# A change to a kernel

A Trainium2 kernel in raw Bass. Each change is traced through the code before it is run; then its result is given, and at the end why.

## The inputs

The reference program's inputs, by name, type and shape:

~~~text
L0_attn_x: float32 [2, 1024, 128]
L0_attn_Wq: float32 [512, 128]
L0_attn_Wk: float32 [512, 128]
L0_attn_Wv: float32 [1024, 128]
L0_attn_Wa: float32 [1024, 128]
L0_attn_ba: float32 [1024]
L0_attn_Wb: float32 [8, 128]
L0_attn_bb: float32 [8]
L0_attn_Wg: float32 [1024, 128]
L0_attn_Wo: float32 [128, 1024]
L0_attn_qc_w: float32 [512, 1, 4]
L0_attn_qc_b: float32 [512]
L0_attn_kc_w: float32 [512, 1, 4]
L0_attn_kc_b: float32 [512]
L0_attn_vc_w: float32 [1024, 1, 4]
L0_attn_vc_b: float32 [1024]
L0_attn_ln_w: float32 [128]
L0_attn_ln_b: float32 [128]
L0_ffn_router_w: float32 [8, 128]
L0_ffn_w1: float32 [128, 1536]
L0_ffn_w2: float32 [1536, 128]
L1_attn_w_kv_down: float32 [128, 128]
L1_attn_w_kv_up: float32 [128, 2048]
L1_attn_w_q: float32 [128, 1024]
L1_attn_w_out: float32 [1024, 128]
L1_ffn_W_router: float32 [128, 8]
L1_ffn_b_router: float32 [8]
L1_ffn_W1: float32 [8, 128, 512]
L1_ffn_b1: float32 [8, 512]
L1_ffn_W2: float32 [8, 512, 128]
L1_ffn_b2: float32 [8, 128]
~~~

## The kernel

This version passes the check below. Parts that the changes do not touch are left out, as marked.

~~~python
from contextlib import ExitStack
import concourse.bass as bass
from concourse import mybir
F32 = mybir.dt.float32
BF16 = mybir.dt.bfloat16
ALU = mybir.AluOpType
ACT = mybir.ActivationFunctionType
AX = mybir.AxisListType
P = 128
B, T, C = 2, 1024, 128
NT = B * T // P
H, DK, DV, TAPS = 8, 64, 128, 4
G = H * DK // P
TS = 64
NS = T // TS
CH = 16
NC = TS // CH
BK = 4
NB = CH // BK
EPS = 1e-5
LOOK = TAPS - 1
class Ring:
    def __init__(self, slots, by_vector):
        self.slots, self.by_vector = slots, by_vector
        self.names = [name for part in slots for name in part]
        self.order = list(dict.fromkeys(name.split(".")[0] for name in self.names))
    def done(self, f, item):
        return f * len(self.order) + self.order.index(item) + 1
    def kept(self, count):
        filled = [self.order[k % len(self.order)] for k in range(count)]
        vector = filled[-1] in self.by_vector
        return vector, sum((item in self.by_vector) == vector for item in filled)
class Chain:
    def __init__(self, engine, semaphore):
        self.engine, self.semaphore, self.count = engine, semaphore, 0
    def step(self, instruction):
        self.count += 1
        instruction.then_inc(self.semaphore, 1)
        self.engine.wait_ge(self.semaphore, self.count)
# ... lines 40 to 46 left out
def make_constants(nc, pool, made, cst):
    ch = Chain(pool, made)
# ... lines 49 to 51 left out
        ch.step(nc.gpsimd.memset(cst[name][:, :], value))
        ch.step(select(out=cst[name][:, :], in_=cst[name][:, :], pattern=[[-1, P]], compare_op=ALU.is_equal,
                       fill=fill, base=0, channel_multiplier=1))
# ... lines 55 to 63 stand in the diff
            rows = slice(BK * H * i, BK * H * (i + 1))
            v = cst["head_masks"][rows, part, :].rearrange("p (i h s) -> p i h s", i=NB, h=H)
            ch.step(select(out=v, in_=v, pattern=[[0, NB], [-BK, H], [0, BK]], compare_op=ALU.is_ge, fill=0.0,
# ... lines 67 to 79 left out
        ch.step(select(out=v, in_=v, pattern=[[-2 * BK, G]], compare_op=ALU.is_ge, fill=0.0, base=0,
                       channel_multiplier=1))
        ch.step(select(out=v, in_=v, pattern=[[2 * BK, G]], compare_op=ALU.is_ge, fill=0.0, base=2 * BK - 1,
                       channel_multiplier=-1))
    ch.step(nc.gpsimd.memset(cst["above_diag"][:, :], 0.0))
    ch.step(select(out=cst["above_diag"][:, :], in_=cst["above_diag"][:, :], pattern=[[-1, P]],
                   compare_op=ALU.is_ge, fill=-1e30, base=0, channel_multiplier=1))
    ch.step(nc.gpsimd.memset(cst["lower"][:, :, :], 1.0))
    ch.step(select(out=cst["lower"][:, :, :], in_=cst["lower"][:, :, :], pattern=[[1, NE], [-1, NE]],
                   compare_op=ALU.is_gt, fill=0.0, base=0, channel_multiplier=0))
    ch.step(nc.gpsimd.memset(cst["ident16"][:, :], 1.0))
    ch.step(select(out=cst["ident16"][:, :], in_=cst["ident16"][:, :], pattern=[[-1, P]],
                   compare_op=ALU.is_equal, fill=0.0, base=0, channel_multiplier=1))
def delta_attention(nc, cst, ps, d, res):
    with ExitStack() as ctx:
        def sb(name, shape, dt=F32):
            return ctx.enter_context(nc.sbuf_tensor(name, shape, dt))
        def sem(name):
            return ctx.enter_context(nc.semaphore(name))
        HB = H * B
        DS = 3
# ... lines 101 to 108 stand in the diff
        wb = sb("wb", [P, H])
# ... lines 110 to 116 stand in the diff
        kq = sb("kq", [P, 2, B, NC, 2, NB, G, 2, BK])
        mt = sb("mt", [P, 2, HB * NBLK, BK, BK])
        load_x, load_w, load_b, cst_made = sem("a_load_x"), sem("a_load_w"), sem("a_load_b"), sem("a_cst_made")
        load_tap = [sem(f"a_load_tap{j}") for j in range(TAPS)]
        with ExitStack() as once:
            wraw = once.enter_context(nc.sbuf_tensor("wraw", [P, 2 * G * P + H * DV], F32))
            wtap = once.enter_context(nc.sbuf_tensor("wtap", [P, TAPS, 2 * G * P + H * DV], F32))
            with nc.Block() as block:
                @block.sync
                def _(sp):
                    for lo, hi, name in ((0, G * P, "WqT"), (G * P, 2 * G * P, "WkT"), (2 * G * P, 2 * G * P + H * DV, "WvT")):
                        sp.dma_start(wraw[:, lo:hi], d[name]).then_inc(load_x, 16)
# ... lines 129 to 135 stand in the diff
                    for dst, src in ((wa[:, :], d["WaT"]), (wg[:, :], d["WgT"]), (conv_b[:, :], d["conv_b"]),
                                     (ln_w[:, :], d["ln_w"]), (ln_b[:, :], d["ln_b"]), (res[:, 1:, :], d["x_tok"])):
                        sp.dma_start(dst, src).then_inc(load_w, 16)
                    sp.wait_ge(load_w, 16 * 8)
# ... lines 140 to 146 stand in the diff
                def _(dve):
                    nc.vector.memset(state[:, :, :, :], 0.0)
                    nc.vector.memset(kq[:, :, :, :, :, :, :, :, :].rearrange("p f b c q i g h s -> p (f b c q i g h s)"), 0.0)
                    nc.vector.memset(mt[:, :, :, :, :], 0.0)
                    dve.wait_ge(load_x, 16 * 3)
                    for j in range(TAPS):
                        dve.wait_ge(load_tap[j], 16)
                        nc.vector.tensor_tensor(taps[:, j, :], wraw[:, :], wtap[:, j, :], ALU.mult)
# ... lines 155 to 161 stand in the diff
        th = sb("th", [P, H, B, TS])
        ex = sb("ex", [P, H, B, TS])
        di = sb("di", [P, 3, HB * NC, CH])
        rr = sb("rr", [P, H, B, TS])
        near = sb("near", [P, G, B, NBLK, 6])
        gn = sb("gn", [P, H, B, NBLK, 6])
# ... lines 168 to 176 left out
        wt = sb("wt", [P, B, P])
        o = vd
# ... lines 179 to 188 stand in the diff
        z_ready, w_ready, wt_ready, wt_kept = two("z_ready"), two("w_ready"), two("wt_ready"), two("wt_kept")
        p_ready, s_ready, s_back, o_ready, o_kept = (two("p_ready"), two("s_ready"), two("s_back"), two("o_ready"),
                                                     two("o_kept"))
        decay_in = [[sem(f"a_decay_in{b}{k}") for k in range(DS)] for b in range(B)]
        dve_chain, pool_chain = sem("a_dve_chain"), sem("a_pool_chain")
        every = list(S.values()) + [dve_chain, pool_chain] + decay_in[0] + decay_in[1]
# ... lines 195 to 216 stand in the diff
            return NC * f + (j + 1) // 2, 1 - j % 2
        def pe_item(pe, ring, f, nx, name, at_next, at_last):
            item, _, half = name.partition(".")
            r = ring.done(f, item)
            out = bank(ring, f, item)
            if r > len(BANKS) and half != "1":
                vector, count = ring.kept(r - len(BANKS))
# ... lines 224 to 235 stand in the diff
                    pe.wait_ge(S["copied"], 16 * (cc // NC))
# ... lines 237 to 276 stand in the diff
                    t = 2 * int(j) + u
                    if kind in "qkv":
                        t += {"q": 0, "k": G, "v": 2 * G}[kind]
                        for tap in range(TAPS):
                            mm = pe.matmul(part, lhsT=taps[:, tap, t * P:(t + 1) * P],
# ... lines 282 to 295 stand in the diff
            if item in PRODUCTS:
                cc, b = product_of(f, int(item[-1]))
# ... lines 298 to 300 left out
                nc.scalar.copy(kt[:, n % 2, :], out[:, 2 * P:3 * P]).then_inc(S["kt_made"], 1)
                return
# ... lines 303 to 311 stand in the diff
                last_one = nc.scalar.copy(ends[:, :], out[0:HB * NC, 0:P])
            elif kind == "g":
                if j == "0":
                    act.wait_ge(S["gated"], 2 * f + 2)
                part = gate[:, int(j) * HALF:(int(j) + 1) * HALF]
                last_one = run(part, out, ACT.Tanh, scale=0.5)
            elif kind == "c":
# ... lines 319 to 328 stand in the diff
                if item == "a0" and f >= 1:
                    act.wait_ge(S["m_done"], f)
                for u in range(2):
                    part = out[:, u * N:(u + 1) * N].rearrange("p (b t) -> p b t", b=B)
                    t = 2 * int(j) + u
                    if kind == "q":
                        last_one = run(qk[:, t, :, :], part, ACT.Silu, bias=conv_b[:, t:t + 1])
                    elif kind == "k":
# ... lines 337 to 344 stand in the diff
            last_one.then_inc(S["ring_act"], 1)
        flat = lambda x: x[:, :, :, :].rearrange("p h b t -> p (h b t)")
        def wait_kept(engine, ring, f, item):
            vector, count = ring.kept(ring.done(f, item))
            engine.wait_ge(S["ring_dve" if vector else "ring_act"], count)
        def dve_piece(dve, ch, ring, f, nx, q, at_last):
# ... lines 351 to 358 stand in the diff
                if f:
# ... lines 360 to 369 stand in the diff
            if q in decay_steps:
                decays_piece(dve, ch, ring, f, nx, *decay_steps[q])
# ... lines 372 to 377 left out
        def decays_piece(dve, ch, ring, f, nx, step, half):
# ... lines 379 to 381 left out
            if step == 0:
                wait_kept(dve, ring, f, "a3" if half else "a1")
# ... lines 384 to 386 left out
            if step == 1:
                ch.step(stt(out=D, in0=t, scalar=1.0, in1=inv, op0=ALU.add, op1=ALU.mult))
            if step == 2:
# ... lines 390 to 396 stand in the diff
            blocks = slice(0, HB * NBLK) if half == 2 else slice(half * HB * NBLK // 2, (half + 1) * HB * NBLK // 2)
            R = rr[:, :, :, :].rearrange("p h b (n i) -> p (h b n) i", i=BK)[:, blocks]
            NN = gn[:, :, :, :, :].rearrange("p h b n e -> p (h b n) e")[:, blocks]
# ... lines 400 to 406 stand in the diff
            if step == 1:
                ch.step(tt(NN[:, :, 3:5], NN[:, :, 3:5], R[:, :, 2:4], ALU.mult))
# ... lines 409 to 426 left out
            if step == 11:
                stt(out=M[:, :, 12:13], in0=t1[:, :, 0:1], scalar=-1.0, in1=t1[:, :, 1:2], op0=ALU.mult,
                    op1=ALU.subtract).then_inc(S["m_done"], 1)
        def act_diagonal(act, f, nx, half):
            blocks = slice(half * HB * NBLK // 2, (half + 1) * HB * NBLK // 2)
            act.wait_ge(S["r_made"], 2 * f + half + 1)
            R = rr[:, :, :, :].rearrange("p h b (n i) -> p (h b n) i", i=BK)[:, blocks]
# ... lines 434 to 440 stand in the diff
            pool.wait_ge(S["d_done"], f + 1)
            heads = slice(half * H // 2, (half + 1) * H // 2)
            inv = di[:, 1, half * HB * NC // 2:(half + 1) * HB * NC // 2, :]
            vv = vd[:, nx, heads, :, :].rearrange("p h b (c t) -> p (h b c) t", t=CH)
            nc.gpsimd.tensor_tensor(vv[:, :, 1:CH], vv[:, :, 1:CH], inv[:, :, 0:CH - 1], ALU.mult).then_inc(S["prepared"], 1)
        def pool_prepare(pool, ring, f, nx, part, after=None):
# ... lines 447 to 453 stand in the diff
                    nc.gpsimd.tensor_tensor(nn[:, :, lo:hi], kk[:, :, dist:BK], kk[:, :, 0:BK - dist], ALU.mult).then_inc(
                        S["near_done"], 1)
                return
            h = part
            wait_kept(pool, ring, f, "q1")
            pool.wait_ge(S["near_done"], 3 * (f + 1))
            if after:
                pool.wait_ge(*after)
            rows = slice(DK * h, DK * h + DK)
            for i in range(2):
                for g in range(G):
                    src = qk[rows, g + (0 if i else G), :, :].rearrange("p b (c i s) -> p (b c) i s", i=NB, s=BK)
                    dst = kq[rows, nx, :, :, i, :, g, h, :].rearrange("p b c i s -> p (b c) i s")
                    nc.gpsimd.tensor_copy(dst, src).then_inc(S["copied"], 1)
            pool.wait_ge(S["copied"], 16 * f + 8 * (h + 1))
        def scan(ch, multiply, f, nx):
# ... lines 470 to 473 left out
                if t < CH - 1:
                    ch.step(step)
# ... lines 476 to 483 stand in the diff
            n = B * cc + b
            if cc >= 2:
                pool.wait_ge(p_ready[b], cc - 1)
            nc.gpsimd.tensor_tensor(kfull[:, n % 4, :, :], kt[:, n % 2, :].unsqueeze(1).to_broadcast([P, G, P]),
                                    cst["pair_rows"][:, :].unsqueeze(2).to_broadcast([P, G, P]), ALU.mult).then_inc(
                S["k_kept"], 1)
        def dve_masks(n, products, kept):
            nc.vector.tensor_tensor(gq[:, n % 4, :, :], products[:, 0:2 * P].rearrange("p (q r) -> p q r", q=2),
                                    cst["head_masks"][:, :, :], ALU.mult).then_inc(kept, 1)
# ... lines 493 to 498 stand in the diff
            for b in range(B):
                if cc >= DS:
                    sp.wait_ge(s_ready[b], cc - DS + 1)
                for h in range(2):
                    sp.dma_start(decay[DK * h:DK * h + DK, cc % DS, b, :, :], rows[h, b, c].partition_broadcast(DK)).then_inc(
                        decay_in[b][cc % DS], 16)
        first_products = ps[:, 2, :]
        with nc.Block() as block:
            @block.tensor
            def _(pe):
                for b in range(B):
                    pe.matmul(ps[:, 4 + b, :], lhsT=cst["ident"][:, :], rhs=state[:, b, :, :].rearrange("p g v -> p (g v)"),
                              start=True, stop=True, skip_group_check=True)
                for item in only_pre.names:
                    pe_item(pe, only_pre, 0, 0, item, 0, 0)
                pe.wait_ge(S["copied"], 16)
                keys = kq[:, 0, 0, 0, :, :, :, :, :].rearrange("p q i g h s -> p (q i g h s)")
                pe.matmul(first_products[:, 0:2 * P], lhsT=keys[:, 0:P], rhs=keys, start=True, stop=True, skip_group_check=True)
# ... lines 517 to 522 stand in the diff
            def _(act):
                for item in only_pre.order:
                    act_item(act, only_pre, 0, 0, item)
                for half in range(2):
                    act_diagonal(act, 0, 0, half)
                act.wait_ge(w_ready[0], 1)
                nc.scalar.copy(kt[:, 0, :], first_products[:, 2 * P:3 * P]).then_inc(wt_kept[0], 1)
            @block.gpsimd
            def _(pool):
                nc.gpsimd.memset(o[:, 1, :, :, :], 0.0)
                nc.gpsimd.memset(w[:, :, :, :, :], 0.0)
# ... lines 534 to 540 stand in the diff
                for half in range(2):
                    pool_values(pool, only_pre, 0, 0, half)
                pool.wait_ge(wt_kept[0], 1)
                pool_keys(pool, 0, 0)
            @block.vector
            def _(dve):
                ch = Chain(dve, dve_chain)
                for q in range(32):
                    dve_piece(dve, ch, only_pre, 0, 0, q, 0)
                    if q == 19:
                        scan(ch, nc.vector.tensor_tensor, 0, 0)
                dve.wait_ge(z_ready[0], 1)
                dve_masks(0, first_products, w_ready[0])
# ... lines 554 to 558 left out
        with nc.Block() as block:
            @block.tensor
            def _(pe):
                halves_of_v = (slice(0, DV // 2), slice(DV // 2, DV))
                def start(cc, b):
# ... lines 564 to 569 left out
                    pe.matmul(z_of(b), lhsT=cst["ident"][:, :], rhs=vdc[:, c], start=True, stop=False,
                              skip_group_check=True)
# ... lines 572 to 574 left out
                    for g in range(G):
                        for half in halves_of_v:
                            mm = pe.matmul(zo[half, :, g, :], lhsT=state[:, b, g, half],
                                           rhs=kq[:, f % 2, b, c, :, :, g, :, :].rearrange("p q i h s -> p (q i) (h s)"),
                                           start=False, stop=(g == G - 1), skip_group_check=True)
                    mm.then_inc(z_ready[b], 1)
# ... lines 581 to 588 left out
                def take_off(cc, b, i):
# ... lines 590 to 595 left out
                    pe.matmul(ps[:, b, cols], lhsT=wt[:, b, :], rhs=gq[:, n % 4, 0, cols], start=False, stop=True,
                              skip_group_check=True).then_inc(z_ready[b], 1)
                def finish(cc, b):
                    n = B * cc + b
                    pe.wait_ge(wt_kept[b], NB * (cc + 1))
                    pe.matmul(ps[:, b, P:2 * P], lhsT=wt[:, b, :], rhs=gq[:, n % 4, 1, :], start=False, stop=True,
                              skip_group_check=True).then_inc(o_ready[b], 1)
# ... lines 603 to 606 left out
                    for g in range(G):
                        mm = pe.matmul(ps[:, 4 + b, g * P:(g + 1) * P], lhsT=kfull[:, n % 4, g, :], rhs=wt[:, b, :],
                                       start=False, stop=True, skip_group_check=True)
                    mm.then_inc(p_ready[b], 1)
# ... lines 611 to 637 left out
            def _(sp):
                for cc in range(NC * NS):
                    f, c = cc // NC, cc % NC
                    if f and c == 0:
# ... lines 642 to 647 stand in the diff
                for cc, x, f, j in halves:
                    nx = 1 - f % 2
# ... lines 650 to 654 left out
                    if j == 1:
                        pool_prepare(pool, both, f, nx, "near")
# ... lines 657 to 665 stand in the diff
            @block.scalar
            def _(act):
                def keep(cc, b, i):
# ... lines 669 to 671 left out
                    rows = slice(BK * H * i, BK * H * (i + 1))
                    nc.scalar.copy(wt[rows, b, :], ps[rows, 2, 0:P]).then_inc(wt_kept[b], 1)
                def put_back(cc, b):
                    act.wait_ge(s_ready[b], cc + 1)
                    nc.scalar.copy(ps[:, 4 + b, :].rearrange("p (g v) -> p g v", g=G), state[:, b, :, :]).then_inc(s_back[b], 1)
# ... lines 677 to 700 left out
            def _(dve):
# ... lines 702 to 721 left out
                def update(cc, b):
                    dve.wait_ge(p_ready[b], cc + 1)
                    dve.wait_ge(decay_in[b][cc % DS], 32 * (cc // DS + 1))
                    nc.vector.tensor_tensor(state[:, b, :, :], ps[:, 4 + b, :].rearrange("p (g v) -> p g v", g=G),
                                            decay[:, cc % DS, b, :, :], ALU.mult).then_inc(s_ready[b], 1)
# ... lines 727 to 754 left out
        with nc.Block() as block:
            @block.tensor
            def _(pe):
                for item in only_post.names:
                    pe_item(pe, only_post, 0, 1, item, 0, NS - 1)
                for item in only_post.slots[0]:
                    pe_item(pe, only_post, 1, 1, item, 0, NS - 1)
            @block.scalar
            def _(act):
                act_norm(act, only_post, 0)
# ... lines 765 to 775 stand in the diff
                for f in range(2):
                    for q in range(32):
                        dve_piece(dve, ch, only_post, f, 1, q, NS - 2 + f)
def layer_norm(nc, ctx, cst, ps, res, xT, name, loads=(), arrived=(), out=None):
    GT = 4
    groups = range(NT // GT)
    with ExitStack() as own:
        def sb(n, shape, dt=F32):
            return own.enter_context(nc.sbuf_tensor(f"{name}_{n}", shape, dt))
        total, mean, var, std = (sb(n, [P, NT]) for n in ("total", "mean", "var", "std"))
        sq = sb("sq", [P, NT, C])
        centred, squared, summed, rooted, done, turned, stored, chain = (
# ... lines 788 to 792 left out
        with nc.Block() as block:
            @block.sync
            def _(sp):
                for semaphore, pairs in loads:
                    for dst, src in pairs:
                        sp.dma_start(dst, src).then_inc(semaphore, 16)
                for semaphore, transfers in arrived:
                    sp.wait_ge(semaphore, 16 * transfers)
                if out is not None:
                    for g in groups:
                        sp.wait_ge(done, g + 1)
                        sp.dma_start(of(out, g), of(res, g)).then_inc(stored, 16)
                    sp.wait_ge(stored, 16 * len(groups))
            @block.vector
            def _(dve):
# ... lines 808 to 813 left out
                for g in groups:
                    dve.wait_ge(squared, g + 1)
                    nc.vector.tensor_reduce(of(var, g), of(sq, g), axis=AX.X, op=ALU.add).then_inc(summed, 1)
# ... lines 817 to 822 left out
            def _(act):
                for g in groups:
                    act.wait_ge(centred, g + 1)
                    nc.scalar.activation(of(sq, g), of(res, g), ACT.Square).then_inc(squared, 1)
                for g in groups:
                    act.wait_ge(summed, g + 1)
                    nc.scalar.activation(of(std, g), of(var, g), ACT.Sqrt, bias=cst["eps"][:, 0:1], scale=1.0 / C).then_inc(
                        rooted, 1)
                if xT is not None:
                    for g in groups:
                        act.wait_ge(turned, g + 1)
                        nc.scalar.copy(xT[:, g * GT * P:(g + 1) * GT * P], ps[:, g, :])
            @block.tensor
            def _(pe):
                if xT is not None:
                    for g in groups:
                        pe.wait_ge(done, g + 1)
                        for t in range(GT):
                            mm = pe.transpose(ps[:, g, t * P:(t + 1) * P], res[:, GT * g + t, :], cst["ident"][:, :])
                        mm.then_inc(turned, 1)
NE = 8
TOP = 2
def route(nc, ctx, cst, ps, xT, wr, bias, comb, name):
    with ExitStack() as own:
        def sb(n, shape):
            return own.enter_context(nc.sbuf_tensor(f"{name}_{n}", shape, F32))
        score, shifted, part = sb("score", [P, NT, NE]), sb("shifted", [P, NT, NE]), sb("part", [P, NT, NE])
        above, equal = sb("above", [P, NT, NE, NE]), sb("equal", [P, NT, NE, NE])
        rank, total = sb("rank", [P, NT, NE]), sb("total", [P, NT])
        logits, scored, shift_done, exp_done, chain = (ctx.enter_context(nc.semaphore(f"{name}_{n}")) for n in
# ... lines 853 to 855 left out
        with nc.Block() as block:
            @block.tensor
            def _(pe):
                for n in range(NT):
                    mm = pe.matmul(out[:, n, :], lhsT=xT[:, n * P:(n + 1) * P], rhs=wr[:, :], start=True, stop=True,
                                   skip_group_check=True)
                mm.then_inc(logits, 1)
            @block.scalar
            def _(act):
                if bias is None:
                    act.wait_ge(logits, 1)
                    nc.scalar.activation(score[:, :, :], out, ACT.Sigmoid).then_inc(scored, 1)
                else:
                    act.wait_ge(shift_done, 1)
                    nc.scalar.activation(part[:, :, :], shifted[:, :, :], ACT.Exp).then_inc(exp_done, 1)
# ... lines 871 to 908 left out
        def sb(n, shape):
            return own.enter_context(nc.sbuf_tensor(f"{name}_{n}", shape, F32))
# ... lines 911 to 1043 left out
AH, AD = 16, 64
NP = AH // 2
# ... lines 1046 to 1050 left out
        def sb(n, shape, dt=F32):
            return own.enter_context(nc.sbuf_tensor("b_" + n, shape, dt))
# ... lines 1053 to 1272 left out
            def _(pool):
                for w in range(W):
                    pool.wait_ge(recip_done, w + 1)
                    nc.gpsimd.tensor_copy(spread[:, w % 2, :, :], inv[:, w % 2, :].unsqueeze(2).to_broadcast(
                        [P, 4, AD])).then_inc(spread_done, 1)
# ... lines 1278 to 1313 left out
def project_out(nc, ctx, ps, wout, yT, res, loads):
    out_done = ctx.enter_context(nc.semaphore("b_out_done"))
    with nc.Block() as block:
        @block.sync
        def _(sp):
            for semaphore, pairs in loads:
                for dst, src in pairs:
                    sp.dma_start(dst, src).then_inc(semaphore, 16)
        @block.tensor
        def _(pe):
            for n in range(NT):
                for m in range(NP):
                    mm = pe.matmul(ps[:, n // 4, (n % 4) * P:(n % 4 + 1) * P], lhsT=yT[:, m, n * P:(n + 1) * P],
                                   rhs=wout[:, m, :], start=(m == 0), stop=(m == NP - 1), skip_group_check=True)
                if n % 4 == 3:
                    mm.then_inc(out_done, 1)
        @block.vector
        def _(dve):
            for m in range(NT // 4):
                dve.wait_ge(out_done, m + 1)
                part = res[:, 4 * m:4 * m + 4, :]
                nc.vector.tensor_tensor(part, part, ps[:, m, :].rearrange("p (t c) -> p t c", t=4), ALU.add)
F0_WIDTHS = [128] * 4 + [256] * 4
F1_WIDTHS = [512] * NE
def program(nc, d, out):
    with ExitStack() as ctx:
# ... lines 1340 to 1347 stand in the diff
        stream = sb("stream", [P, 1 + NT, C])
        res = stream[:, 1:, :]
        delta_attention(nc, cst, ps, d, stream)
        xT = sb("xTn", [C, B * T])
# ... lines 1352 to 1357 left out
        with ExitStack() as own:
            ff = sum(F0_WIDTHS)
            w1, w2, wr = (own.enter_context(nc.sbuf_tensor(n, shape, F32)) for n, shape in
# ... lines 1361 to 1368 left out
        yT = sb("b_yT", [P, NP, B * T])
# ... lines 1370 to 1372 left out
        b1, b2, br = sb("f1_b1", [P, ff // P]), sb("f1_b2", [NE, C]), sb("f1_br", [P, NE])
# ... lines 1374 to 1381 left out
def lay_out(i):
# ... lines 1383 to 1385 left out
    pre = "L0_attn_"
    chan = lambda v, n: v.reshape(n, P).T
    taps = np.concatenate([a[pre + n + "_w"][:, 0, :] for n in ("qc", "kc", "vc")], 0).T
    rows = lambda w: w.reshape(-1, P, C).transpose(1, 0, 2)
    return {
        "xT": x.transpose(2, 0, 1), "x_tok": x.reshape(B, NT, TS, C).transpose(0, 2, 1, 3).reshape(P, NT, C),
        "WqT": a[pre + "Wq"].T, "WkT": a[pre + "Wk"].T, "WvT": a[pre + "Wv"].T, "WaT": a[pre + "Wa"].T,
# ... lines 1393 to 1399 stand in the diff
        "f1_w1": a["L1_ffn_W1"].transpose(1, 0, 2), "f1_w2": rows(a["L1_ffn_W2"]), "f1_wr": a["L1_ffn_W_router"],
        "f1_b1": chan(a["L1_ffn_b1"].reshape(-1), sum(F1_WIDTHS) // P), "f1_b2": a["L1_ffn_b2"], "f1_br": a["L1_ffn_b_router"],
# ... lines 1402 to 1413 left out
~~~

## The check

Each version is built for the chip and then run in the instruction-level simulator with its race detector on. The run must end, and the outputs must be finite and agree with the reference within bounds. A version can fail by a data race, a semaphore race, a deadlock, NaN or inf, wrong values, a read of memory that it has not written, or a refusal by the build. The simulator fills memory that was never written with NaN and refuses most reads of bytes that still belong to an earlier tile.

## Change 1, to the kernel above

~~~diff
--- before.py
+++ after.py
@@ -55,9 +55,10 @@
     ch.step(nc.gpsimd.memset(cst["eps"][:, :], EPS))
     ch.step(nc.gpsimd.memset(cst["minus_half"][:, :], -0.5))
     ch.step(nc.gpsimd.memset(cst["mean_col"][:, :], 1.0 / P))
-    ch.step(nc.gpsimd.memset(cst["head_sum"][:, :, :], 0.0))
+    ch.step(nc.gpsimd.memset(cst["mean_rows"][:, :], 1.0 / P))
+    ch.step(nc.gpsimd.memset(cst["head_sum"][:, :], 0.0))
     for h in range(2):
-        ch.step(nc.gpsimd.memset(cst["head_sum"][DK * h:DK * h + DK, h, :], 1.0))
+        ch.step(nc.gpsimd.memset(cst["head_sum"][DK * h:DK * h + DK, h:h + 1], 1.0))
     ch.step(nc.gpsimd.memset(cst["head_masks"][:, :, :], -1.0 / DK))
     for part in range(2):
         for i in range(NB):
@@ -101,8 +102,8 @@
         NBLK = TS // BK
         N = B * TS
         HALF = 4 * N
-        PAD = TS
-        xT = sb("xT", [P, B, PAD + T + TS])
+        PAD = LOOK + 1
+        xT = sb("xT", [P, B, PAD + T])
         taps = sb("taps", [P, TAPS, 2 * G * P + H * DV])
         wa = sb("wa", [P, H * DV])
         wg = sb("wg", [P, H * DV])
@@ -110,7 +111,7 @@
         wo = sb("wo", [P, H, C])
         conv_b = sb("conv_b", [P, 2 * G + H])
         bias_a = sb("bias_a", [P, 3, H])
-        bias_b = sb("bias_b", [P, 2, H])
+        bias_b = sb("bias_b", [H, 2])
         ln_w = sb("ln_w", [P, 1])
         ln_b = sb("ln_b", [P, 1])
         state = sb("state", [P, B, G, DV])
@@ -129,7 +130,7 @@
                     for j in range(TAPS):
                         sp.dma_start(wtap[:, j, :], d["taps"][j, :].partition_broadcast(P)).then_inc(load_tap[j], 16)
                     for dst, src in ((wb[:, :], d["WbT"]), (bias_a[:, 0, :], d["ba"]),
-                                     (bias_b[:, 0, :], d["bb"].partition_broadcast(P)), (wo[:, :, :], d["WoT"])):
+                                     (bias_b[:, 0:1], d["bb"]), (wo[:, :, :], d["WoT"])):
                         sp.dma_start(dst, src).then_inc(load_b, 16)
                     for b in range(B):
                         sp.dma_start(xT[:, b, PAD:PAD + T], d["xT"][:, b, :]).then_inc(load_w, 16)
@@ -140,7 +141,6 @@
                 @block.gpsimd
                 def _(pool):
                     nc.gpsimd.memset(xT[:, :, 0:PAD], 0.0)
-                    nc.gpsimd.memset(xT[:, :, PAD + T:], 0.0)
                     nc.gpsimd.memset(res[:, 0, :], 0.0)
                     make_constants(nc, pool, cst_made, cst)
                 @block.vector
@@ -155,7 +155,7 @@
                     dve.wait_ge(load_b, 16 * 4)
                     nc.vector.tensor_scalar(bias_a[:, 1, :], bias_a[:, 0, :], 0.5, None, ALU.mult)
                     nc.vector.tensor_scalar(bias_a[:, 2, :], bias_a[:, 0, :], -1.0, None, ALU.mult)
-                    nc.vector.tensor_scalar(bias_b[:, 1, :], bias_b[:, 0, :], 0.5, None, ALU.mult)
+                    nc.vector.tensor_scalar(bias_b[:, 1:2], bias_b[:, 0:1], 0.5, None, ALU.mult)
                     nc.vector.tensor_scalar(wo[:, :, :], wo[:, :, :], 0.5, None, ALU.mult)
         qk = sb("qk", [P, 2 * G, B, TS])
         vd = sb("vd", [P, 2, H, B, TS])
@@ -179,10 +179,15 @@
         gate = sb("gate", [P, H * N])
         cs = sb("cs", [P, H * N])
         sq = sb("sq", [P, H * N])
-        var = sb("var", [P, H])
-        rstd = sb("rstd", [P, H])
-        yT = sb("yT", [C, N])
-        names = ("ring_done ring_act ring_dve near_done copied m_done normed rstd_done gated "
+        NEAR = B * NBLK * 6
+        PART = H * N // 4
+        rstd = sb("rstd", [P, PART])
+        rate_rows = sb("rate_rows", [H, N])
+        rates_dram = nc.dram_tensor("rates_dram", (2, H, N), F32).ap()
+        rstd_dram = nc.dram_tensor("rstd_dram", (2, P, PART), F32).ap()
+        near_rows = sb("near_rows", [P, NEAR])
+        near_dram = nc.dram_tensor("near_dram", (2, P, NEAR), F32).ap()
+        names = ("ring_done ring_act ring_dve rates_stored near_stored rstd_stored rates_in near_in rstd_in near_done copied m_done scaled normed rstd_done gated "
                  "prepared d_done r_made diag_made kt_made k_kept ends_stored")
         S = {n: sem("a_" + n) for n in names.split()}
         two = lambda n: [sem(f"a_{n}{b}") for b in range(B)]
@@ -195,22 +200,22 @@
         for pair in (z_ready, w_ready, wt_ready, wt_kept, p_ready, s_ready, s_back, o_ready, o_kept):
             every += pair
         PRODUCTS = tuple(f"p{j}" for j in range(2 * NC))
-        BY_DVE = ("rs0", "rs1", "yt") + PRODUCTS
-        BOTH = [["rs0", "rs1", "k0.0"], ["k0.1"], ["k1.0"], ["k1.1", "p0"],
-                [], [], ["a0"], ["a1", "p1"],
-                ["n0", "n1"], ["wo.0"], ["wo.1", "b0", "b1"], ["a2", "p2"],
-                ["c0", "yt"], ["n2", "n3"], ["b2", "b3"], ["a3", "p3"],
-                ["c1"], ["var.0"], ["var.1", "g0"], ["g1", "p4"],
-                ["q0.0"], ["q0.1"], ["q1.0", "q1.1"], ["p5", "v0.0"],
-                ["v0.1"], ["v1.0"], ["v1.1"], ["p6", "v2.0"],
-                ["v2.1"], ["v3.0"], ["v3.1"], ["dt", "p7"]]
-        POST = ("rs0", "rs1", "wo", "yt", "g0", "g1", "c0", "c1", "var")
+        BY_DVE = ("wo",) + PRODUCTS
+        BOTH = [["k0.0"], ["k0.1"], ["k1.0"], ["k1.1", "p0"],
+                ["q0.0"], ["q0.1"], ["b", "a0"], ["n", "a1", "p1"],
+                ["wo.0"], ["wo.1"], ["a2"], ["a3", "p2"],
+                ["g0.0"], ["g0.1"], ["c0"], ["p3"],
+                ["g1.0"], ["g1.1"], ["c1"], ["p4"],
+                ["var", "q1.0"], ["q1.1"], ["v0.0"], ["v0.1", "p5"],
+                ["v1.0"], ["v1.1"], ["v2.0"], ["v2.1", "p6"],
+                ["v3.0"], ["v3.1"], ["dt"], ["p7"]]
+        POST = ("wo", "g0", "g1", "c0", "c1", "var")
         both = Ring(BOTH, BY_DVE)
         only_pre = Ring([[x for x in part if x.split(".")[0] not in POST + PRODUCTS] for part in BOTH], BY_DVE)
-        only_post = Ring([["rs0", "rs1", "wo.0", "wo.1", "yt"], ["g0", "g1", "c0", "c1", "var.0", "var.1"]], BY_DVE)
+        only_post = Ring([["wo.0", "wo.1"], ["g0.0", "g0.1", "g1.0", "g1.1", "c0", "c1", "var"]], BY_DVE)
         BANKS = (3, 6, 7)
         def columns(n):
-            return PAD + n * TS
+            return PAD + min(max(n, 0), NS - 1) * TS
         def bank(ring, f, item):
             return ps[:, BANKS[(ring.done(f, item) - 1) % len(BANKS)], :]
         def product_of(f, j):
@@ -224,12 +229,11 @@
                 pe.wait_ge(S["ring_dve" if vector else "ring_act"], count)
             kind, j = item[0], item[-1]
             if item == "var":
-                for h in {"0": range(H // 2), "1": range(H // 2, H)}[half]:
-                    if h == 0:
-                        vector, count = ring.kept(ring.done(f, "c1"))
-                        pe.wait_ge(S["ring_act"], count)
-                    mm = pe.matmul(out[:, h:h + 1], lhsT=sq[:, h * N:(h + 1) * N], rhs=cst["mean_col"][:, :], start=True,
-                                   stop=True, skip_group_check=True)
+                vector, count = ring.kept(ring.done(f, "c1"))
+                pe.wait_ge(S["ring_act"], count)
+                for u in range(4):
+                    mm = pe.matmul(out[32 * u:32 * u + 32, 0:PART], lhsT=cst["mean_rows"][:, :],
+                                   rhs=sq[:, u * PART:(u + 1) * PART], start=True, stop=True, skip_group_check=True)
             elif kind == "p":
                 cc, b = product_of(f, int(j))
                 if cc % NC == 0 and cc:
@@ -237,40 +241,31 @@
                 keys = kq[:, cc // NC % 2, b, cc % NC, :, :, :, :, :].rearrange("p q i g h s -> p (q i g h s)")
                 pe.matmul(out[:, 0:2 * P], lhsT=keys[:, 0:P], rhs=keys, start=True, stop=True, skip_group_check=True)
                 mm = pe.transpose(out[:, 2 * P:3 * P], keys[:, 0:P], cst["ident"][:, :])
-            elif kind == "r":
-                if f:
-                    pe.wait_ge(S["rstd_done"], f)
-                for u in range(4):
-                    h = 4 * int(j) + u
-                    mm = pe.transpose(out[:, u * P:(u + 1) * P], rstd[:, h:h + 1].to_broadcast([P, P]), cst["ident"][:, :])
             elif item == "wo":
                 pe.wait_ge(S["gated"], 2 * f + 2)
-                for h in {"": range(H), "0": range(H // 2), "1": range(H // 2, H)}[half]:
-                    mm = pe.matmul(out[:, 0:N], lhsT=wo[:, h, :], rhs=cs[:, h * N:(h + 1) * N], start=(h == 0), stop=(h == H - 1))
-            elif item == "yt":
-                vector, count = ring.kept(ring.done(f, "wo"))
-                pe.wait_ge(S["ring_act"], count)
-                mm = pe.transpose(out[:, 0:P], yT[:, :], cst["ident"][:, :])
+                for h in {"0": range(H // 2), "1": range(H // 2, H)}[half]:
+                    mm = pe.matmul(out[:, 0:C], lhsT=cs[:, h * N:(h + 1) * N], rhs=wo[:, h, :], start=(h == 0), stop=(h == H - 1))
             elif item == "dt":
                 pe.wait_ge(S["d_done"], f + 1)
                 mm = pe.transpose(out[0:HB * NC, 0:P], di[:, 2 * nx, :, CH - 1], cst["ident"][:, :])
             elif kind == "g":
                 x = xT[:, :, columns(at_last):columns(at_last) + TS]
-                for u in range(4):
+                for u in {"0": range(2), "1": range(2, 4)}[half]:
                     h = 4 * int(j) + u
                     mm = pe.matmul(out[:, u * N:(u + 1) * N].rearrange("p (b t) -> p b t", b=B), lhsT=wg[:, h * P:(h + 1) * P],
                                    rhs=x, start=True, stop=True, skip_group_check=True)
             elif kind == "c":
                 of = o[:, nx, :, :, :].rearrange("p h b t -> p (h b t)")
                 mm = pe.matmul(out, lhsT=cst["centre"][:, :], rhs=of[:, int(j) * HALF:(int(j) + 1) * HALF], start=True, stop=True)
-            elif kind == "n":
-                if j == "0":
-                    pe.wait_ge(S["near_done"], 3 * (f + 1))
-                for u in range(2):
-                    h = 2 * int(j) + u
-                    mm = pe.matmul(out[:, u * B * NBLK * 6:(u + 1) * B * NBLK * 6], lhsT=cst["head_sum"][:, h % 2, :],
-                                   rhs=near[:, h // 2, :, :, :].rearrange("p b n e -> p (b n e)"), start=True, stop=True,
+            elif item == "n":
+                pe.wait_ge(S["near_done"], 3 * (f + 1))
+                for g in range(G):
+                    mm = pe.matmul(out[32 * g:32 * g + 32, 0:NEAR], lhsT=cst["head_sum"][:, :],
+                                   rhs=near[:, g, :, :, :].rearrange("p b n e -> p (b n e)"), start=True, stop=True,
                                    skip_group_check=True)
+            elif item == "b":
+                mm = pe.matmul(out[0:H, 0:N].rearrange("p (b t) -> p b t", b=B), lhsT=wb[:, :],
+                               rhs=xT[:, :, columns(at_next):columns(at_next) + TS], start=True, stop=True, skip_group_check=True)
             else:
                 for u in range(2) if half == "" else [int(half)]:
                     part = out[:, u * N:(u + 1) * N].rearrange("p (b t) -> p b t", b=B)
@@ -282,14 +277,13 @@
                                            rhs=xT[:, :, columns(at_next) - LOOK + tap:columns(at_next) - LOOK + tap + TS], start=(tap == 0),
                                            stop=(tap == TAPS - 1), skip_group_check=True)
                     else:
-                        lhs = wa[:, t * P:(t + 1) * P] if kind == "a" else wb[:, t:t + 1].to_broadcast([P, P])
-                        mm = pe.matmul(part, lhsT=lhs, rhs=xT[:, :, columns(at_next):columns(at_next) + TS], start=True, stop=True,
+                        mm = pe.matmul(part, lhsT=wa[:, t * P:(t + 1) * P], rhs=xT[:, :, columns(at_next):columns(at_next) + TS], start=True, stop=True,
                                        skip_group_check=True)
             if half != "0":
                 mm.then_inc(S["ring_done"], 1)
         def act_item(act, ring, f, nx, name):
             item, _, half = name.partition(".")
-            if item in ("rs0", "rs1", "yt") or half == "0":
+            if item == "wo" or half == "0":
                 return
             act.wait_ge(S["ring_done"], ring.done(f, item))
             out = bank(ring, f, item)
@@ -303,9 +297,17 @@
             kind, j = item[0], item[-1]
             run = nc.scalar.activation
             if item == "var":
-                last_one = nc.scalar.copy(var[:, :], out[:, 0:H])
-            elif item == "wo":
-                last_one = nc.scalar.copy(yT[:, :], out[:, 0:N])
+                if f >= 1:
+                    act.wait_ge(S["rstd_stored"], 16 * f)
+                last_one = nc.scalar.copy(rstd[:, :], out[:, 0:PART])
+            elif item == "b":
+                if f >= 1:
+                    act.wait_ge(S["rates_stored"], 16 * f)
+                last_one = run(rate_rows[:, :], out[0:H, 0:N], ACT.Tanh, bias=bias_b[:, 1:2], scale=0.5)
+            elif item == "n":
+                if f >= 1:
+                    act.wait_ge(S["near_stored"], 16 * f)
+                last_one = nc.scalar.mul(near_rows[:, :], out[:, 0:NEAR], 0.5 / DK)
             elif item == "dt":
                 if f >= 1:
                     act.wait_ge(S["ends_stored"], 16 * f)
@@ -319,10 +321,6 @@
                 part = slice(int(j) * HALF, (int(j) + 1) * HALF)
                 nc.scalar.copy(cs[:, part], out)
                 last_one = run(sq[:, part], out, ACT.Square)
-            elif kind == "n":
-                size = B * NBLK * 6
-                last_one = nc.scalar.mul(gn[:, 2 * int(j):2 * int(j) + 2, :, :, :].rearrange("p h b n e -> p (h b n e)"),
-                                         out[:, 0:2 * size], 0.5 / DK)
             else:
                 if item == "k0" and f >= 1:
                     act.wait_ge(S["copied"], 16 * f)
@@ -337,8 +335,6 @@
                         last_one = run(qk[:, G + t, :, :], part, ACT.Silu, bias=conv_b[:, G + t:G + t + 1])
                     elif kind == "v":
                         last_one = run(vd[:, nx, t, :, :], part, ACT.Silu, bias=conv_b[:, 2 * G + t:2 * G + t + 1])
-                    elif kind == "b":
-                        last_one = run(rr[:, t, :, :], part, ACT.Tanh, bias=bias_b[:, 1, t:t + 1], scale=0.5)
                     else:
                         run(th[:, t, :, :], part, ACT.Tanh, bias=bias_a[:, 1, t:t + 1], scale=0.5)
                         last_one = run(ex[:, t, :, :], part, ACT.Exp, bias=bias_a[:, 2, t:t + 1], scale=-1.0)
@@ -351,8 +347,9 @@
             post, pre = "wo" in ring.order, "k0" in ring.order
             if q in (0, 1) and post:
                 part = slice(q * HALF, (q + 1) * HALF)
-                dve.wait_ge(S["ring_done"], ring.done(f, f"rs{q}"))
-                nc.vector.tensor_tensor(cs[:, part], cs[:, part], bank(ring, f, f"rs{q}"), ALU.mult).then_inc(S["ring_dve"], 1)
+                if f:
+                    dve.wait_ge(S["rstd_in"], 16 * f)
+                nc.vector.tensor_tensor(cs[:, part], cs[:, part], sq[:, part], ALU.mult).then_inc(S["scaled"], 1)
             if q in (5, 6) and post:
                 part = slice((q - 5) * HALF, (q - 4) * HALF)
                 dve.wait_ge(S["normed"], f + 1)
@@ -360,10 +357,10 @@
                     wait_kept(dve, ring, f - 1, f"g{q - 5}")
                 stt(out=cs[:, part], in0=gate[:, part], scalar=1.0, in1=cs[:, part], op0=ALU.add, op1=ALU.mult).then_inc(
                     S["gated"], 1)
-            if q == 13 and post:
-                dve.wait_ge(S["ring_done"], ring.done(f, "yt"))
+            if q == 11 and post:
+                dve.wait_ge(S["ring_done"], ring.done(f, "wo"))
                 tile = res[:, at_last + 1:at_last + 2, :]
-                nc.vector.tensor_tensor(tile, tile, bank(ring, f, "yt")[:, 0:P].unsqueeze(1), ALU.add).then_inc(S["ring_dve"], 1)
+                nc.vector.tensor_tensor(tile, tile, bank(ring, f, "wo")[:, 0:C].unsqueeze(1), ALU.add).then_inc(S["ring_dve"], 1)
             if not pre:
                 return
             decay_steps = {8: (0, 0), 9: (1, 0), 10: (2, 0), 12: (3, 0), 16: (0, 1), 17: (1, 1), 18: (2, 1), 19: (3, 1)}
@@ -390,7 +387,7 @@
                 ch.step(ts(D, D, -0.25, 1.0, ALU.mult, ALU.add))
                 ch.step(stt(out=D, in0=t, scalar=1.0, in1=D, op0=ALU.add, op1=ALU.mult))
             if step == 3:
-                wait_kept(dve, ring, f, "b3" if half else "b1")
+                dve.wait_ge(S["rates_in"], 16 * (2 * f + half + 1))
                 r = flat(rr)[:, part]
                 stt(out=r, in0=r, scalar=1.0, in1=inv, op0=ALU.add, op1=ALU.mult).then_inc(S["r_made"], 1)
         def inverse_piece(dve, ch, ring, f, nx, step, half):
@@ -400,7 +397,7 @@
             M = mt[:, nx, blocks, :, :].rearrange("p n i j -> p n (i j)")
             t0, t1 = tmp[:, blocks, 0, :], tmp[:, blocks, 1, :]
             if step in (0, 1):
-                wait_kept(dve, ring, f, "n3" if half else "n1")
+                dve.wait_ge(S["near_in"], 16 * (2 * f + half + 1))
                 dve.wait_ge(S["r_made"], 2 * f + half + 1)
             if step == 0:
                 ch.step(tt(NN[:, :, 0:3], NN[:, :, 0:3], R[:, :, 1:4], ALU.mult))
@@ -434,7 +431,7 @@
             M = mt[:, nx, blocks, :, :].rearrange("p n i j -> p n (i j)")
             nc.scalar.mul(M[:, :, 0:16:5], R, 0.5).then_inc(S["diag_made"], 1)
         def act_norm(act, ring, f):
-            wait_kept(act, ring, f, "rs1")
+            act.wait_ge(S["scaled"], 2 * f + 2)
             nc.scalar.activation(cs[:, :], cs[:, :], ACT.Identity, bias=ln_b[:, 0:1], scale=ln_w[:, 0:1]).then_inc(S["normed"], 1)
         def pool_values(pool, ring, f, nx, half):
             wait_kept(pool, ring, f, "v3" if half else "v1")
@@ -447,7 +444,7 @@
             if part == "near":
                 wait_kept(pool, ring, f, "k1")
                 if f >= 1:
-                    pool.wait_ge(S["ring_done"], ring.done(f - 1, "n3"))
+                    pool.wait_ge(S["ring_done"], ring.done(f - 1, "n"))
                 kk = qk[:, G:2 * G, :, :].rearrange("p g b (n i) -> p (g b n) i", i=BK)
                 nn = near[:, :, :, :, :].rearrange("p g b n e -> p (g b n) e")
                 for lo, hi, dist in ((0, 3, 1), (3, 5, 2), (5, 6, 3)):
@@ -476,8 +473,9 @@
             step.then_inc(S["d_done"], 1)
         def pool_rstd(pool, ch, ring, f):
             wait_kept(pool, ring, f, "var")
-            ch.step(nc.gpsimd.tensor_scalar(rstd[:, :], var[:, :], EPS / DK, None, ALU.add))
-            nc.gpsimd.tensor_tensor(rstd[:, :], rstd[:, :], cst["minus_half"][:, :], ALU.pow).then_inc(S["rstd_done"], 1)
+            ch.step(nc.gpsimd.tensor_scalar(rstd[:, :], rstd[:, :], EPS / DK, None, ALU.add))
+            nc.gpsimd.tensor_tensor(rstd[:, :], rstd[:, :], cst["minus_half"][:, 0:1].to_broadcast([P, PART]),
+                                    ALU.pow).then_inc(S["rstd_done"], 1)
         def dd_of(f):
             return di[:, 2 * f, :, :].rearrange("p (h b c) (i s) -> p h b c i s", h=H, b=B, s=BK)
         def pool_keys(pool, cc, b):
@@ -493,6 +491,30 @@
         def sp_store_ends(sp, ring, f, of):
             wait_kept(sp, ring, f, "dt")
             sp.dma_start(ends_dram[of % 2], ends[:, :]).then_inc(S["ends_stored"], 16)
+        def sp_spread_rates(sp, ring, f, nx):
+            wait_kept(sp, ring, f, "b")
+            sp.dma_start(rates_dram[nx], rate_rows[:, :]).then_inc(S["rates_stored"], 16)
+            wait_kept(sp, ring, f, "n")
+            sp.dma_start(near_dram[nx], near_rows[:, :]).then_inc(S["near_stored"], 16)
+            sp.wait_ge(S["rates_stored"], 16 * (f + 1))
+            if f >= 1:
+                sp.wait_ge(S["m_done"], f)
+                sp.wait_ge(S["diag_made"], 2 * f)
+            for half in range(2):
+                heads = slice(half * H // 2, (half + 1) * H // 2)
+                sp.dma_start(rr[:, heads, :, :].rearrange("p h b t -> p (h b t)"),
+                             rates_dram[nx, heads, :].rearrange("h n -> (h n)").partition_broadcast(P)).then_inc(S["rates_in"], 16)
+                if half == 0:
+                    sp.wait_ge(S["near_stored"], 16 * (f + 1))
+                rows = near_dram[nx].rearrange("(g r) e -> g r e", g=G)[half * G // 2:(half + 1) * G // 2, 0:2, :]
+                sp.dma_start(gn[:, heads, :, :, :].rearrange("p (g r) b n e -> p g (r b n e)", r=2),
+                             rows.rearrange("g r e -> g (r e)").partition_broadcast(P)).then_inc(S["near_in"], 16)
+        def sp_spread_rstd(sp, f):
+            sp.wait_ge(S["rstd_done"], f + 1)
+            sp.dma_start(rstd_dram[f % 2], rstd[:, :]).then_inc(S["rstd_stored"], 16)
+            sp.wait_ge(S["rstd_stored"], 16 * (f + 1))
+            rows = rstd_dram[f % 2].rearrange("(j r) e -> j r e", j=4)[:, 0, :]
+            sp.dma_start(sq[:, :].rearrange("p (j e) -> p j e", j=4), rows.partition_broadcast(P)).then_inc(S["rstd_in"], 16)
         def sp_load_decay(sp, cc):
             f, c = cc // NC % 2, cc % NC
             rows = ends_dram[f].rearrange("(g h b c) v -> h b c g v", g=G, h=2, b=B)
@@ -517,6 +539,7 @@
                 pe.transpose(first_products[:, 2 * P:3 * P], keys[:, 0:P], cst["ident"][:, :]).then_inc(z_ready[0], 1)
             @block.sync
             def _(sp):
+                sp_spread_rates(sp, only_pre, 0, 0)
                 sp_store_ends(sp, only_pre, 0, 0)
                 sp.wait_ge(S["ends_stored"], 16)
             @block.scalar
@@ -534,7 +557,7 @@
                 nc.gpsimd.memset(wt[:, :, :], 0.0)
                 nc.gpsimd.memset(cs[:, :], 0.0)
                 nc.gpsimd.memset(gate[:, :], 0.0)
-                nc.gpsimd.memset(rstd[:, :], 0.0)
+                nc.gpsimd.memset(sq[:, :], 0.0)
                 pool_prepare(pool, only_pre, 0, 0, "near")
                 pool_prepare(pool, only_pre, 0, 0, 0)
                 pool_prepare(pool, only_pre, 0, 0, 1)
@@ -642,6 +665,13 @@
                         sp_store_ends(sp, both, f - 1, f)
                         sp.wait_ge(S["ends_stored"], 16 * f)
                     sp_load_decay(sp, cc)
+                    if c == 1:
+                        sp_spread_rates(sp, both, f, 1 - f % 2)
+                    if c == NC - 1:
+                        sp_spread_rstd(sp, f)
+                sp.wait_ge(S["rstd_in"], 16 * NS)
+                sp.wait_ge(S["rates_in"], 32 * NS)
+                sp.wait_ge(S["near_in"], 32 * NS)
             @block.gpsimd
             def _(pool):
                 ch = Chain(pool, pool_chain)
@@ -657,9 +687,9 @@
                     if j == 5:
                         scan(ch, nc.gpsimd.tensor_tensor, f, nx)
                     if j == 6:
+                        pool_rstd(pool, ch, both, f)
                         pool_prepare(pool, both, f, nx, 0, (S["k_kept"], B * pc + pb))
                         pool_prepare(pool, both, f, nx, 1)
-                        pool_rstd(pool, ch, both, f)
                     if j == 7:
                         pool_values(pool, both, f, nx, 0)
                         pool_values(pool, both, f, nx, 1)
@@ -765,11 +795,13 @@
                 for item in only_post.order:
                     act_item(act, only_post, 0, 1, item)
                 act_norm(act, only_post, 1)
-                act_item(act, only_post, 1, 1, "wo")
             @block.gpsimd
             def _(pool):
                 ch = Chain(pool, pool_chain)
                 pool_rstd(pool, ch, only_post, 0)
+            @block.sync
+            def _(sp):
+                sp_spread_rstd(sp, 0)
             @block.vector
             def _(dve):
                 ch = Chain(dve, dve_chain)
@@ -1340,8 +1372,8 @@
         def sb(name, shape, dt=F32):
             return ctx.enter_context(nc.sbuf_tensor(name, shape, dt))
         ps = ctx.enter_context(nc.psum_tensor("ps", [P, 8, 512], F32))
-        cst = {"ident": sb("ident", [P, P]), "centre": sb("centre", [P, P]), "mean_col": sb("mean_col", [P, 1]), "minus_half": sb("minus_half", [P, H]),
-               "head_sum": sb("head_sum", [P, 2, P]), "head_masks": sb("head_masks", [P, 2, P]), "eps": sb("eps", [P, 1]),
+        cst = {"ident": sb("ident", [P, P]), "centre": sb("centre", [P, P]), "mean_col": sb("mean_col", [P, 1]), "minus_half": sb("minus_half", [P, 1]), "mean_rows": sb("mean_rows", [P, 32]),
+               "head_sum": sb("head_sum", [P, 32]), "head_masks": sb("head_masks", [P, 2, P]), "eps": sb("eps", [P, 1]),
                "pair_rows": sb("pair_rows", [P, G]), "lower": sb("lower", [P, NE, NE]),
                "above_diag": sb("above_diag", [P, P], BF16),
                "ident16": sb("ident16", [P, P], BF16)}
@@ -1393,7 +1425,7 @@
         "WgT": a[pre + "Wg"].T, "WbT": a[pre + "Wb"].T,
         "WoT": a[pre + "Wo"].reshape(C, H, DV).transpose(2, 1, 0), "taps": taps,
         "conv_b": np.concatenate([chan(a[pre + n + "_b"], m) for n, m in (("qc", G), ("kc", G), ("vc", H))], 1),
-        "ba": chan(a[pre + "ba"], H), "bb": a[pre + "bb"], "ln_w": a[pre + "ln_w"][:, None], "ln_b": a[pre + "ln_b"][:, None],
+        "ba": chan(a[pre + "ba"], H), "bb": a[pre + "bb"][:, None], "ln_w": a[pre + "ln_w"][:, None], "ln_b": a[pre + "ln_b"][:, None],
         "f0_w1": a["L0_ffn_w1"], "f0_w2": rows(a["L0_ffn_w2"]), "f0_wr": a["L0_ffn_router_w"].T,
         "w_kv_down": a["L1_attn_w_kv_down"], "w_q": a["L1_attn_w_q"], "w_kv_up": a["L1_attn_w_kv_up"],
         "w_out": rows(a["L1_attn_w_out"]),
~~~

### Trace

1. Hunks in order.
- Constants: `mean_rows` [P,32] is new; `head_sum` becomes [P,32] with one column per head.
- `xT` shrinks to PAD 4 and no tail; `bias_b` becomes [H,2].
- `rstd` [P,256], `rate_rows`, `near_rows`, three DRAM scratch tensors and nine semaphores are added.
- `BOTH`, `POST`, `BY_DVE` and `columns` change; `rs`, `yt`, `n0..n3` and `b0..b3` go, and `n` and `b` arrive.
- PE and ACT items `var`, `wo`, `g`, `n`, `b` are rewritten.
- DVE: the q 0/1 scaling reads `sq`; `wo` is added to `res` at q 11; steps wait on `rates_in` and `near_in`.
- `act_norm` waits on `scaled`; the pool near step waits on `n`; `pool_rstd` is reshaped and moved.
- SP gains `sp_spread_rates`, called in the first and main blocks, and `sp_spread_rstd`, called in the main and last blocks.
- Host: `bb` gets a second axis.

2. Constants. `memset(cst["head_sum"][DK * h:DK * h + DK, h:h + 1], 1.0)` gives column 0 the sum over partitions 0-63 and column 1 over 64-127. Columns 2-31 are zero from the earlier memset. `mean_rows` is all 1/128. All steps go through `ch.step`, so each is waited for.

3. `columns`. PAD is 4. For n = -1 the clamp gives column 4; for n = NS it gives 4 + 15*64 = 964, ending at 1028 = PAD + T. The lowest tap read is 4 - 3 = 1, inside the memset `xT[:, :, 0:PAD]`. No unwritten byte is reached.

4. PE shapes. N = 128, NBLK = 16, so NEAR = 2*16*6 = 192 and PART = 1024/4 = 256. `n` writes `out[32*g:32*g+32, 0:192]` for g = 0..3, M = 32, start partitions 0/32/64/96, all legal column tiles. `var` writes the same quadrants with 256 columns. All four quadrants are written before ACT copies `out[:, 0:PART]`. `b` writes 8 partitions and ACT reads exactly `out[0:H, 0:N]`, with `bias_b[:, 1:2]` on the same 8 partitions.

5. `wo` output turned round. `lhsT=cs[:, h*N:(h+1)*N]`, `rhs=wo[:, h, :]` gives tokens by channels, which is the layout of `res`; that makes the removed `yt` transpose unnecessary. Does the bank survive until the DVE reads it? `wo` is in `BY_DVE`, its reader increments `ring_dve`, and PE reuse waits through `kept`. For the tail, `only_post` has 7 items, so `wo` at f = 1 is count 8; PE emits 7 items and then `wo`, reaching 8. Its reuse wait covers 5 items, ending in `c1`, with 4 ACT increments. That agrees.

6. Double use of `sq`. ACT writes squares at `c0`/`c1`, PE reads them for `var`, then SP overwrites `sq` with the spread rstd, and DVE reads it at q 0/1 of the next frame. The SP write follows `rstd_done`, which follows ACT's `rstd` copy, which follows PE's `var`. The next ACT square follows `act.wait_ge(S["gated"], 2 * f + 2)` at `g0`, and `gated` follows the scaling through `normed`. The first frame reads the zero from `memset(sq[:, :], 0.0)`. Only one `rstd_in` transfer is outstanding at a time, since the next needs a `var` that depends on the previous one having been read. This reuse is ordered.

7. DRAM round trips. `rates_dram` is read only after `rates_stored` reaches 16*(f+1); `near_dram` after `near_stored` does; `rstd_dram` after `rstd_stored`. Each of those semaphores has one transfer in flight when it is waited for. `near_rows` and `rate_rows` are rewritten by ACT only after the stored counts of 16*f. Sound.

8. Overwriting `rr` and `gn`. SP waits `m_done` >= f and `diag_made` >= 2f before loading, which cover the DVE inverse steps and ACT's diagonal of the previous frame, as far as printed lines show readers.

9. The spread loads themselves. In `sp_spread_rates`, `for half in range(2)` issues `rr[:, heads...]` with `.then_inc(S["rates_in"], 16)` and `gn[:, heads...]` with `.then_inc(S["near_in"], 16)`. The DVE waits `rates_in` >= `16 * (2 * f + half + 1)`. For f = 0, half 0 that is 16, while two transfers each add 16. Is half 1's transfer held until half 0's lands? Between the two stands only `sp.wait_ge(S["near_stored"], 16 * (f + 1))`, which concerns the earlier store to DRAM. No line waits on `rates_in` or `near_in` before issuing half 1. Both transfers of each pair are therefore in flight together.

10. Could issue order on SP save it? The Trainium skill's DMA page says a completion is not FIFO per issuing engine, and that with two DMAs sharing one semaphore the count can be filled by the later one's early engine completions while the earlier has not fully landed. So `rates_in` = 16 could be 10 increments of half 0 plus 6 of half 1. The DVE then runs step 3 on heads 0-3 of `rr` with partitions still unwritten. The passing code uses one semaphore per tap (`load_tap[j]`) where single arrivals are awaited, and waits for totals elsewhere (`load_x` at 48, `decay_in` at 32 per slot).

11. The same holds for `near_in`: `dve.wait_ge(S["near_in"], 16 * (2 * f + half + 1))`. If one step serves both halves at `half == 2`, its count would be 48 at f = 0; the callers in lines 372 to 377 are left out, so nothing rests on that. A middle frame, f = 5, waits for 176 while the pair runs from 160 to 192: again ambiguous. In the first block f = 0 already meets the one on `rates_in` at q = 12.

12. Remaining places. `pool_rstd` uses a [P,1] broadcast against [P,256] on SBUF, and its in-place steps are chained. Moved to the front of j = 6, it still follows `var` in slot 20. SP at c = 3 blocks on `rstd_done`, with decay for that chunk already issued, so no cycle shows. Space grows by about 2 KiB against savings of similar size. Ends of blocks: SP waits `rstd_in`, `rates_in` and `near_in` at full totals, and the new semaphores are in `every`.

13. Weighing. The ordering of buffers, shapes and banks closes. The half-0 waits on `rates_in` and `near_in` can be met by increments from either of two unordered transfers, on every frame beginning with the first. The detector should report this as a semaphore race; a data race on `rr` is the same fault seen from the memory side. The forecast is a semaphore race in the first block.

Verdict before the run: it fails with a semaphore race (chance of passing: 13 in 100).

### Result

The version failed with a semaphore race.

~~~text
SemaphoreRace: DVE (I-448) waits for semaphore $114 a_rates_in >= 16, which can be met by SP (I-328) (incremented it to 16) and also by SP (I-331) (incremented it to 32): on hardware the wait may pass after either.
~~~

## Trying a fix

Steps 9 to 11 found it: DVE (I-448) waits for $114 a_rates_in >= 16, while SP's unordered half loads I-328 and I-331 share that semaphore. near_in repeats the slip. Each half needs its own semaphore; this keeps both loads in flight.

~~~diff
--- before.py
+++ after.py
@@ -188,5 +188,5 @@
         near_rows = sb("near_rows", [P, NEAR])
         near_dram = nc.dram_tensor("near_dram", (2, P, NEAR), F32).ap()
-        names = ("ring_done ring_act ring_dve rates_stored near_stored rstd_stored rates_in near_in rstd_in near_done copied m_done scaled normed rstd_done gated "
+        names = ("ring_done ring_act ring_dve rates_stored near_stored rstd_stored rates_in0 rates_in1 near_in0 near_in1 rstd_in near_done copied m_done scaled normed rstd_done gated "
                  "prepared d_done r_made diag_made kt_made k_kept ends_stored")
         S = {n: sem("a_" + n) for n in names.split()}
@@ -388,5 +388,5 @@
                 ch.step(stt(out=D, in0=t, scalar=1.0, in1=D, op0=ALU.add, op1=ALU.mult))
             if step == 3:
-                dve.wait_ge(S["rates_in"], 16 * (2 * f + half + 1))
+                dve.wait_ge(S[f"rates_in{half}"], 16 * (f + 1))
                 r = flat(rr)[:, part]
                 stt(out=r, in0=r, scalar=1.0, in1=inv, op0=ALU.add, op1=ALU.mult).then_inc(S["r_made"], 1)
@@ -398,5 +398,5 @@
             t0, t1 = tmp[:, blocks, 0, :], tmp[:, blocks, 1, :]
             if step in (0, 1):
-                dve.wait_ge(S["near_in"], 16 * (2 * f + half + 1))
+                dve.wait_ge(S[f"near_in{half}"], 16 * (f + 1))
                 dve.wait_ge(S["r_made"], 2 * f + half + 1)
             if step == 0:
@@ -504,10 +504,10 @@
                 heads = slice(half * H // 2, (half + 1) * H // 2)
                 sp.dma_start(rr[:, heads, :, :].rearrange("p h b t -> p (h b t)"),
-                             rates_dram[nx, heads, :].rearrange("h n -> (h n)").partition_broadcast(P)).then_inc(S["rates_in"], 16)
+                             rates_dram[nx, heads, :].rearrange("h n -> (h n)").partition_broadcast(P)).then_inc(S[f"rates_in{half}"], 16)
                 if half == 0:
                     sp.wait_ge(S["near_stored"], 16 * (f + 1))
                 rows = near_dram[nx].rearrange("(g r) e -> g r e", g=G)[half * G // 2:(half + 1) * G // 2, 0:2, :]
                 sp.dma_start(gn[:, heads, :, :, :].rearrange("p (g r) b n e -> p g (r b n e)", r=2),
-                             rows.rearrange("g r e -> g (r e)").partition_broadcast(P)).then_inc(S["near_in"], 16)
+                             rows.rearrange("g r e -> g (r e)").partition_broadcast(P)).then_inc(S[f"near_in{half}"], 16)
         def sp_spread_rstd(sp, f):
             sp.wait_ge(S["rstd_done"], f + 1)
@@ -671,6 +671,7 @@
                         sp_spread_rstd(sp, f)
                 sp.wait_ge(S["rstd_in"], 16 * NS)
-                sp.wait_ge(S["rates_in"], 32 * NS)
-                sp.wait_ge(S["near_in"], 32 * NS)
+                for half in range(2):
+                    sp.wait_ge(S[f"rates_in{half}"], 16 * NS)
+                    sp.wait_ge(S[f"near_in{half}"], 16 * NS)
             @block.gpsimd
             def _(pool):
~~~

Each new semaphore gets one load per frame, and the next frame's load follows `m_done`, which likely follows the DVE waits on both halves. Its count 16 * (f + 1) then names one transfer. Steps 0 and 1 likely never run with half 2, since their `r_made` wait would already be out of step. Two more semaphores should fit. The main risk is a second fault hidden so far, in the left-out callers or the numerical rewrites. Chance of passing: 77 in 100.

The patched version passed the check.

The pass confirms that one semaphore per half removes the reported race; the patched version was not run on a chip. The patch cures the fault, adds no wait between the two loads and gives up no part of the change. The `near_in` hunks were not tested alone. That `m_done` follows the DVE waits of both halves rests on left-out callers, as the forecast's "likely" shows. The printed lines show no other place to mend.

## Why change 1 failed

The deciding rule is in the message and in the Trainium skill's DMA page: two DMAs in flight that share one semaphore can fill a count before the first has landed. A chip could be harmed: the DVE could read stale or unwritten `rr` partitions (not run). In the passing kernel ACT wrote `rr` and `gn` itself, and `wait_kept` on `b1`/`b3` and `n1`/`n3` ordered the reads.

The trace in hindsight. Steps 9 and 10 decided it, and the cause is the right one.
- Step 1, "nine semaphores": seven names are new.
- Step 5, "`only_post` has 7 items" and "count 8": it has 6 (`wo`, `g0`, `g1`, `c0`, `c1`, `var`), so `wo` at f = 1 is count 7. Its wait covers 4 items ending in `c0`, with 3 ACT increments, not "5 items, ending in `c1`" with 4.
- Step 12, "Ends of blocks": the full-total waits stand in the main block alone.

Step 11's open doubt about `half == 2` is settled: with it, steps 0 and 1 of the patched version would look up a missing `near_in2`, and the version passed. Step 8 rested partly on left-out readers. Step 11's `near_in` fault has the same form, but the message does not name it; the patched version does not have it.

To carry over. When a consumer awaits several DMAs one at a time on one semaphore, check that each increment that a wait does not count is ordered after that wait or after the increments that it counts.
